# Two transformer layers with attention and sorted mixture-of-experts feed-forward

A Trainium2 kernel in raw Bass, and a series of changes to it. Each change is traced through the code, then its result is given.

The kernel keeps 1024 rows of 256 values in `xr` as eight tiles of 128 rows and runs two layers on five hand-written engine programs ordered by semaphores. In each layer Vector normalises the rows and routes them; Vector and Pool build one-hot slots in `amat`, `eq4` and `bmat`, and the Tensor engine's `place` matmuls turn these into token indices and weights for 48 or 64 expert tiles. Pool then gathers rows by indirect DMA, the Tensor engine runs the expert matmuls with the expert number held in registers, Scalar and Vector apply the gate, and SP stores the sorted rows. Between these steps `project` writes the attention inputs of each tile alternately to PSUM banks 4–5 and 6–7, counted by `qkv_done` and `qkv_read`. Layer 0's head-by-head attention follows its expert tiles, and the rows of `xr` are stored at the end.

## The inputs

The reference program's inputs, by name, type and shape:

~~~text
L0_attn_x: float32 [4, 256, 256]
L0_attn_Wq: float32 [256, 256]
L0_attn_Wk: float32 [256, 256]
L0_attn_Wv: float32 [256, 256]
L0_attn_Wo: float32 [256, 256]
L0_ffn_router_weight: float32 [16, 256]
L0_ffn_router_bias: float32 [16]
L0_ffn_gate_up_proj: float32 [16, 256, 512]
L0_ffn_gate_up_proj_bias: float32 [16, 512]
L0_ffn_down_proj: float32 [16, 256, 256]
L0_ffn_down_proj_bias: float32 [16, 256]
L1_attn_Wqk: float32 [256, 256]
L1_attn_bqk: float32 [256]
L1_attn_Wv: float32 [256, 256]
L1_attn_bv: float32 [256]
L1_attn_Wu: float32 [256, 256]
L1_attn_bu: float32 [256]
L1_attn_Wo: float32 [256, 256]
L1_attn_bo: float32 [256]
L1_attn_ln_g: float32 [256]
L1_attn_ln_b: float32 [256]
L1_ffn_router_w: float32 [256, 32]
L1_ffn_w_gate: float32 [32, 256, 96]
L1_ffn_w_up: float32 [32, 256, 96]
L1_ffn_w_down: float32 [32, 96, 256]
L1_ffn_ws_gate: float32 [256, 512]
L1_ffn_ws_up: float32 [256, 512]
L1_ffn_ws_down: float32 [512, 256]
~~~

## The kernel

This version passes the check below. Parts that the changes do not touch are left out, as marked.

~~~python
import concourse.bass as bass
from concourse import mybir
from contextlib import ExitStack
P = 128
D = 256
KD = D // P
TOK = 1024
NTT = TOK // P
TOPK = 4
HEADS, DH = 16, 16
BATCH, SEQ = 4, 256
HALF = 8
MASKED = 1.0e30
E0, F0 = 16, 256
E1, F1 = 32, 96
SH = 512
LIMIT, ALPHA = 7.0, 1.702
EPS = 1e-5
def tiles_needed(experts):
    n = TOK * TOPK // P + experts - 1
    return -(-n // 4) * 4
NT0, NT1 = tiles_needed(E0), tiles_needed(E1)
C_ID, C_IOTA, C_TOK, C_MASK, C_TRI, C_BD, C_COS, C_SIN, C_PMOD, C_END = (
# ... lines 24 to 45 left out
def build_program(nc, x, consts, wqkv0, wo0, wr0, rb0, gub0, dnb0, gu0, dn0,
                  wqvu1, b768, wo1, lnrow, bo1, wr1, gu1, dn1, wsgu, wsdn, out):
    f32, f32r, bf16, i32, u32 = mybir.dt.float32, mybir.dt.float32r, mybir.dt.bfloat16, mybir.dt.int32, mybir.dt.uint32
    ALU, ACT, AX = mybir.AluOpType, mybir.ActivationFunctionType, mybir.AxisListType
    ctx = ExitStack()
    with ctx:
        def sb(name, shape, dt=f32):
            return ctx.enter_context(nc.sbuf_tensor(name, shape, dt))
        def sem(name):
            return ctx.enter_context(nc.semaphore(name))
        xn_dram = [nc.dram_tensor(f"xn_rows{n}", (TOK, D), f32, kind="Internal").ap() for n in (0, 1)]
        ys_dram = [nc.dram_tensor(f"sorted_rows{n}", (nt * P, D), f32, kind="Internal").ap()
# ... lines 58 to 118 left out
        oTs = xn[:, 4:6, :]
        fsum = til[:, 4608:5120].rearrange("p (t n) -> p t n", t=2)
        ftanh = xn[:, 0:2, :]
        fsil = xn[:, 2:4, :]
        shg = big[:, 6144:10240].rearrange("p (h m t) -> p h m t", h=2, m=4)
        shs = til[:, 2048:3072].rearrange("p (s t) -> p s t", s=2)
        a1T = til[:, 3072:3584].rearrange("p (s k t) -> p s k t", s=2, k=KD)
        fbuf = til[:, 3584:4096].rearrange("p (s n) -> p s n", s=2)
        fsig = til[:, 512:1024].rearrange("p (s n) -> p s n", s=2)
        rou = sb("rou", [P, 3584])
        oh = rou[:, 0:512].bitcast(bf16)
        sl4 = rou[:, 512:1536]
        eq4 = sl4.rearrange("p (s k n) -> p s k n", s=4, k=TOPK)
        amat = rou[:, 1536:3584].rearrange("p (s k n) -> p s k n", s=4, k=TOPK)
        bmat = til[:, 2048:4096].rearrange("p (s k n) -> p s k n", s=4, k=TOPK)
        cg = rou[:, 0:2048].rearrange("p (s k n) -> p s k n", s=2, k=TOPK)
        csum0 = til[:, 4096:4608]
        csum = rou[:, 2048:2560]
        vst = rou[:, 2048:3072].rearrange("p (s t h d) -> p s t h d", s=2, t=2, h=HALF)
        cf = rou[:, 2560:3072].rearrange("p (s n) -> p s n", s=2)
        rtmp = rou[:, 3072:3584].rearrange("p (w h d) -> p w h d", w=2, d=DH)
        gub_f, dnb_f, bsp = til[0:96, 0:512], til[0:96, 512:768], til[0:96, 768:1024].bitcast(bf16)
        f1r = big[:, 0:2048].rearrange("p (t n) -> p t n", t=NTT)
        a1r = big[:, 2048:4096].rearrange("p (t n) -> p t n", t=NTT)
        qexp = big[:, 4096:6144].rearrange("p (t n) -> p t n", t=NTT)
        bnst = sb("bnst", [P, NTT, 6])
        mv = sb("mv", [P, NTT, 2])
# ... lines 146 to 165 left out
        gidx = sb("gidx", [P, NT1], u32)
        wtile = sb("wtile", [P, NT1])
        texcol = sb("texcol", [P, 1])
        texi = sb("texi", [P, NT1], i32)
        selc = sb("selc", [96, NT0], bf16)
        idxs = sb("idxs", [P, 4], u32)
        idx4 = sb("idx4", [P, 2, TOPK], u32)
        stk = sb("stk", [P, 2, 2, SEQ])
        mxs = sb("mxs", [P, 4, 2])
        rec = sb("rec", [P, 2, HALF])
        ps = ctx.enter_context(nc.psum_tensor("ps", [P, 8, 512], f32))
        psf = ps[:, :, :].rearrange("p b n -> p (b n)")
        s_x = [sem(f"x_in{h}") for h in range(2)]
        s_cst, s_wr, s_bias, s_wqkv, s_wo0, s_w0, s_w1, s_wqvu1, s_small1, s_tab1 = map(sem, (
            "cst_in", "wr_in", "bias_in", "wqkv_in", "wo_in", "experts0_in", "experts1_in", "wqvu1_in",
            "small1_in", "tables1_in"))
        s_cbf = sem("casts_done")
        s_bsp = sem("bias_split_done")
        s_pool = sem("pool_chain")
        s_dve = sem("dve_chain")
        s_out = sem("out_stored")
        class Layer:
            def __init__(self, n):
                self.n, self.E, self.F, self.NT = n, (E0, E1)[n], (F0, F1)[n], (NT0, NT1)[n]
                self.KF, self.FP = -(-self.F // P), min(self.F, P)
                self.xnT = (xnT0, xnT1)[n]
                self.wr = (wr0_sb, wr1_sb)[n]
# ... lines 193 to 234 left out
        L = [Layer(0), Layer(1)]
# ... lines 236 to 250 left out
        def ge(eng, s, v):
            if not isinstance(v, int) or v > 0:
                eng.wait_ge(s, v)
        def run_steps(eng, total, body, first, rounds, stages):
# ... lines 255 to 271 left out
            for u in range(first + body * rounds, total + max(lags)):
                step(u, None)
        def run_tiles(eng, s, stages, rows=()):
            def slot4(work):
                return lambda t, j: work(t, j % 4)
            body = 8 if s.n else 4
            tile_stages = [(lag, every, slot4(work)) for lag, every, work in stages]
            run_steps(eng, s.NT, body, 8, (s.NT - 8) // body, tile_stages + (list(rows) if s.n else []))
        def run_heads(eng, stages):
            run_steps(eng, BATCH * HEADS, HEADS, 12, BATCH - 1, stages)
        block = ctx.enter_context(nc.Block())
        @block.sync
        def _(sp):
            x_rows = x.rearrange("(t p) d -> p t d", p=P)
            for h, t in enumerate((slice(0, 4), slice(4, 8))):
                sp.dma_start(xr[:, t, :], x_rows[:, t, :]).then_inc(s_x[h], 16)
            sp.dma_start(cst[:, :], consts).then_inc(s_cst, 16)
            sp.dma_start(wr0_sb[:, :, :], wr0).then_inc(s_wr, 16)
            sp.dma_start(rb0_sb[:, :], rb0.partition_broadcast(P)).then_inc(s_wr, 16)
            for j in range(3):
                sp.dma_start(gub_f[32 * j:32 * j + E0, :], gub0).then_inc(s_bias, 16)
                sp.dma_start(dnb_f[32 * j:32 * j + E0, :], dnb0).then_inc(s_bias, 16)
            sp.dma_start(wqkv_sb[:, :, :], wqkv0).then_inc(s_wqkv, 16)
            def load_experts0(c):
                e = slice(c * 4, c * 4 + 4)
                sp.dma_start(gu0_sb.rearrange("p (e n) -> p e n", e=E0)[:, e, :], gu0[:, e, :]).then_inc(s_w0, 16)
                sp.dma_start(dn0_sb.rearrange("p (e n) -> p e n", e=E0)[:, e, :], dn0[:, e, :]).then_inc(s_w0, 16)
            load_experts0(0)
            load_experts0(1)
            def store_xn(s):
                for i in range(NTT):
                    sp.wait_ge(s.xn_ready, i + 1)
                    sp.dma_start(xn_dram[s.n][i * P:(i + 1) * P, :], xn[:, i, :]).then_inc(s.xn_stored, 16)
            def store_tiles(s):
                rows = ys_dram[s.n].rearrange("(t p) d -> t p d", p=P)
                with sp.Fori(0, s.NT // 4) as g:
                    for j in range(4):
                        t = g * 4 + j
                        sp.wait_ge(s.y_ready, t + 1)
                        sp.dma_start(rows[t], ybuf[:, j, :]).then_inc(s.y_stored[j], 16)
            store_xn(L[0])
            load_experts0(2)
            load_experts0(3)
            sp.dma_start(wo0_sb[:, :, :], wo0).then_inc(s_wo0, 16)
            sp.dma_start(wr1_sb[:, :, :], wr1).then_inc(s_small1, 16)
            sp.dma_start(b768_sb[:, :], b768.partition_broadcast(P)).then_inc(s_small1, 16)
            sp.dma_start(lnb_sb[:, :], lnrow[1:2, :].partition_broadcast(P)).then_inc(s_small1, 16)
            sp.wait_ge(L[0].qkv_done, NTT)
            sp.dma_start(wqkv_sb[:, :, :], wqvu1).then_inc(s_wqvu1, 16)
            store_tiles(L[0])
            sp.wait_ge(L[0].y_done, NT0)
            for c in range(8):
                sp.wait_ge(s_f, c + 1)
                e = slice(c * 4, c * 4 + 4)
                sp.dma_start(gu1_sb.rearrange("p (e n) -> p e n", e=E1)[:, e, :], gu1[:, e, :]).then_inc(s_w1, 16)
                sp.dma_start(dn1_sb.rearrange("p (e n) -> p e n", e=E1)[:, e, :], dn1[:, e, :]).then_inc(s_w1, 16)
            sp.dma_start(wsgu_sb, wsgu).then_inc(s_tab1, 16)
            sp.dma_start(wsdn_sb, wsdn).then_inc(s_tab1, 16)
            sp.dma_start(wo1_sb, wo1).then_inc(s_tab1, 16)
            sp.dma_start(lng_sb, lnrow[0:1, :].partition_broadcast(P)).then_inc(s_tab1, 16)
            sp.dma_start(bo1_sb, bo1.partition_broadcast(P)).then_inc(s_tab1, 16)
            store_xn(L[1])
            store_tiles(L[1])
            for i in range(NTT):
                sp.wait_ge(L[1].g_done, i + 1)
                sp.dma_start(out[i * P:(i + 1) * P, :], xr[:, i, :]).then_inc(s_out, 16)
            sp.wait_ge(s_out, 16 * NTT)
        @block.gpsimd
        def _(po):
            chain = [0]
            def link(ins):
                chain[0] += 1
                ins.then_inc(s_pool, 1)
                po.wait_ge(s_pool, chain[0])
            held = po.alloc_register("held")
            po.reg_mov(held, 0)
            def here():
                po.reg_add(held, held, 0)
            def onehots(s):
                for i in range(NTT):
                    po.wait_ge(s.eq_ready, i + 1)
                    eq = eq4[:, i % 4, :, 0:s.NT]
                    po.tensor_tensor(bmat[:, i % 4, :, s.NT:2 * s.NT], eq, wtop[:, i, :].unsqueeze(2).broadcast_to([P, TOPK, s.NT]), ALU.mult)
                    po.tensor_tensor(bmat[:, i % 4, :, 0:s.NT], eq, tokid[:, i:i + 1].unsqueeze(2).broadcast_to([P, TOPK, s.NT]), ALU.mult)\
                      .then_inc(s.ab_ready, 1)
            def gather_tiles(s):
                ge(po, s.xn_stored, 16 * NTT)
                po.wait_ge(s.idx_ready, 1)
                def one(t, j):
                    if not isinstance(t, int) or t >= 4:
                        po.wait_ge(s.xgT_done, t - 3)
                    po.tensor_copy(idxs[:, j:j + 1], gidx[:, bass.ds(t, 1)]).then_inc(s.icol, 1)
                    po.wait_ge(s.icol, t + 1)
                    here()
                    po.indirect_dma_start(xg[:, j, :], None, xn_dram[s.n],
                                          bass.IndirectOffsetOnAxis(ap=idxs[:, j:j + 1], axis=0))\
                      .then_inc(s.xg_full[j], 16)
                def four(g):
                    for j in range(4):
                        one(g * 4 + j, j)
                four(0)
                mixed = BATCH if s.n == 0 else 0
                if s.n == 0:
                    po.memset(vst[:, :, :, :, DH:DH + 1], 1.0)
                    po.memset(vst[:, :, :, :, DH + 1:], 0.0)
                    po.wait_ge(s.qkv_read, 2 * NTT)
                    here()
                    with po.Fori(0, mixed) as g:
                        four(g * 2 + 1)
                        rotate(g * 2, 0, g * 2)
                        four(g * 2 + 2)
                        rotate(g * 2 + 1, 1, g * 2 + 1)
                with po.Fori(0, s.NT // 4 - 1 - 2 * mixed) as g:
                    four(g + 1 + 2 * mixed)
            def rotate(i, tt, n):
# ... lines 387 to 389 left out
                def wide(a, lo, hi):
                    return a[:, :, lo:hi].unsqueeze(2).broadcast_to([P, 2, HEADS, hi - lo])
                po.tensor_tensor(rtmp[:, :, :, 0:half], raw[:, :, :, half:DH], wide(st, 0, half), ALU.mult).then_inc(s_rst, 1)
                po.tensor_tensor(rtmp[:, :, :, half:DH], raw[:, :, :, 0:half], wide(st, half, DH), ALU.mult).then_inc(s_rst, 1)
                po.wait_ge(s_rst, n * 3 + 2)
                here()
                po.tensor_tensor(raw, raw, wide(ct, 0, DH), ALU.mult).then_inc(s_rst, 1)
                po.wait_ge(s_rst, n * 3 + 3)
                here()
# ... lines 399 to 403 left out
                po.wait_ge(s.icol4, i + 1)
                here()
                for k in range(TOPK):
                    po.indirect_dma_start(cg[:, j, k, :], None, ys_dram[s.n],
                                          bass.IndirectOffsetOnAxis(ap=idx4[:, j, k:k + 1], axis=0))\
                      .then_inc(s.cg_full[j], 16)
            def tiles_stored(s):
                for j in range(4):
                    po.wait_ge(s.y_stored[j], 16 * (s.NT // 4))
            link(po.memset(gub_bf[:, :], 0.0))
            link(po.memset(dnb_bf[:, :], 0.0))
            po.wait_ge(s_bias, 96)
            po.wait_ge(s_dve, 1)
            for full, part, n in ((gub_f, gub_bf, 2 * F0), (dnb_f, dnb_bf, D)):
                for j in range(3):
                    rows = slice(32 * j, 32 * j + E0)
                    for m in range(j):
                        link(po.tensor_tensor(bsp[rows, 0:n], full[rows, :], ones_e[rows, 0:1].broadcast_to([E0, n]), ALU.mult))
                        link(po.tensor_tensor(full[rows, :], full[rows, :], bsp[rows, 0:n], ALU.subtract))
                    link(po.tensor_tensor(part[rows, :], full[rows, :], ones_e[rows, 0:1].broadcast_to([E0, n]), ALU.mult))
            po.engine_nop().then_inc(s_bsp, 1)
            onehots(L[0])
            gather_tiles(L[0])
            def one(shape):
                a = ones_e[:, 0:1]
                for _ in shape[2:]:
                    a = a.unsqueeze(1)
                return a.broadcast_to(shape)
            def split(b, j):
                if not isinstance(b, int):
                    po.wait_ge(s_stkT, b * 8 + 4 * j - 4)
                    here()
                raw = [qk_raw[:, bass.ds(b * 2 + tt, 1), :].rearrange("p o (w h d) -> p (o w) h d", w=2, d=DH)
                       [:, :, HALF * j:HALF * (j + 1), :] for tt in range(2)]
                def places(tt, w, part):
                    a = parts[j][:, tt, w, :, :]
                    if w == 0:
                        return a.rearrange("p h (r c d) -> p h r c d", r=2, c=2)[:, :, :, part, :]
                    return a.rearrange("p h (c r d) -> p h c r d", r=2, c=2)[:, :, part, :, :]
                def twice(a):
                    return a.unsqueeze(2).broadcast_to([P, HALF, 2, DH])
# ... lines 445 to 455 left out
            def values(b, j):
# ... lines 457 to 459 left out
                po.tensor_tensor(vst[:, j, :, :, 0:DH], v_rows[:, bass.ds(b * 2, 2), HALF * DH * j:HALF * DH * (j + 1)]
                                 .rearrange("p t (h d) -> p t h d", d=DH), one([P, 2, HALF, DH]), ALU.mult).then_inc(s_vst, 1)
            def fetch(b, j):
                po.tensor_copy(idx4[:, j, :], slotu[0][:, bass.ds(b * 2 * TOPK + j * TOPK, TOPK)]).then_inc(L[0].icol4, 1)
# ... lines 464 to 514 left out
        def _(ac):
            ac.wait_ge(s_dve, 1)
            ac.activation(rstd[:, 0:1], ones_e[:, 0:1], ACT.Sqrt)
            def norm_and_turn(s):
# ... lines 519 to 525 left out
            def top_exp(s):
                ac.wait_ge(s.wexp_in, 1)
                ac.activation(wraw[:, :, :], wraw[:, :, :], ACT.Exp).then_inc(s.wexp_out, 1)
            def tiles(s):
                ac.wait_ge(s.idx_ready, 1)
                def turn(t, j):
                    ac.wait_ge(s.xgT_done, t + 1)
                    if not isinstance(t, int) or t >= 2:
                        ac.wait_ge(s.gu_done, t - 1)
                    ac.activation(xgT[:, j % 2, :, :], ps[:, j % 2, 0:D].rearrange("p (k t) -> p k t", k=KD), ACT.Copy)\
                      .then_inc(s.xgT_ready, 1)
                def gate(t, j):
                    if s.n == 0:
                        ac.wait_ge(s.g_ready, t + 1)
                        ac.activation(sig[:, j % 2, 0:s.F], gbuf[:, j % 2, :], ACT.Sigmoid, scale=ALPHA)\
                          .then_inc(s.sig_ready, 1)
                    else:
                        ac.wait_ge(s.gu_done, t + 1)
                        if not isinstance(t, int) or t >= 2:
                            ac.wait_ge(s.h_ready, t - 1)
                        ac.activation(sig[:, j % 2, 0:s.F], ps[:, 2 + j % 2, 0:s.F], ACT.Sigmoid)\
                          .then_inc(s.sig_ready, 1)
                def weigh(t, j):
                    ac.wait_ge(s.y_done, t + 1)
                    if not isinstance(t, int) or t >= 4:
                        ac.wait_ge(s.y_stored[j], (t - j) * 4)
                    ac.activation(ybuf[:, j, :], ps[:, 6 + j % 2, 0:D], ACT.Copy, scale=wtile[:, bass.ds(t, 1)])\
                      .then_inc(s.y_ready, 1)
                def row_sigmoid(i, j):
                    ac.wait_ge(s_z, i * 3 + 3)
                    if not isinstance(i, int) or i >= 1:
                        ac.wait_ge(s_rowm, i)
                    ac.activation(rowsig, rows1[:, 1:3, bass.ds(i, 1), :].rearrange("p w o n -> p (w o) n"), ACT.Sigmoid)\
                      .then_inc(s_e, 1)
                if s.n == 1:
                    ac.wait_ge(s.xn_stored, 16 * NTT)
                run_tiles(ac, s, [(0, 1, turn), (1, 1, gate), (3, 1, weigh)], [(3, 8, row_sigmoid)])
# ... lines 563 to 573 left out
            def stack(n, j):
                ac.wait_ge(s_stkT, n + 1)
                ac.activation(stk[:, j % 2, :, :].bitcast(f32r), ps[:, 0, :].rearrange("p (w t) -> p w t", w=2), ACT.Copy)                  .then_inc(s_stk, 1)
# ... lines 577 to 584 left out
            def turned0(n, j):
                ac.wait_ge(s_oT, n + 1)
                ac.activation(oTs[:, j, :], ps[:, 7, 0:SEQ], ACT.Copy).then_inc(s_oTr, 1)
            def gate_tanh(b, j):
                ac.wait_ge(s_f, b * 2 + 2)
                ac.activation(ftanh, fsum, ACT.Tanh, scale=0.5).then_inc(s_fe, 1)
# ... lines 591 to 638 left out
        def _(pe):
            now = [pe.alloc_register(f"expert_now{j}") for j in range(4)]
            before = [pe.alloc_register(f"expert_before{j}") for j in range(4)]
            def turn_and_route(s):
                pe.wait_ge(s_cst, 16)
                pe.wait_ge(s_wr if s.n == 0 else s_small1, 32 if s.n == 0 else 48)
                for i in range(NTT + 1):
                    if i < NTT:
# ... lines 647 to 657 left out
                mm.then_inc(s.logits_done, 1)
            def project(s, i):
                if i == 0:
                    if s.n == 0:
                        pe.wait_ge(s_wqkv, 16)
                    else:
                        pe.wait_ge(s_wqvu1, 16)
                if i >= 2:
                    pe.wait_ge(s.qkv_read, (i - 1) * (2 if s.n == 0 else 1))
                b0 = 4 + 2 * (i % 2)
                for n0, n1 in ((0, 512), (512, 768)):
                    for k in range(KD):
                        mm = pe.matmul(psf[:, b0 * 512 + n0:b0 * 512 + n1], s.xnT[:, k, i * P:(i + 1) * P],
                                       wqkv_sb[:, k, n0:n1], start=(k == 0), stop=(k == KD - 1))
                mm.then_inc(s.qkv_done, 1)
            def rank(s):
                pe.wait_ge(s.m_ready, 1)
                pe.wait_ge(s_cbf, 4)
                cnt = mcnt[:, 0:NTT * s.E].rearrange("p (t e) -> p t e", e=s.E)
                out3 = ps[:, 3, 0:NTT * s.E].rearrange("p (t e) -> p t e", e=s.E)
                pe.matmul(out3, tri_bf[:, :], cnt, start=True, stop=False)
                for j in range(NTT - 1):
                    n = NTT - 1 - j
                    pe.matmul(out3[:, j + 1:NTT, :], ones_bf[:, :], cnt[:, j, :].unsqueeze(1).broadcast_to([P, n, s.E]),
                              start=False, stop=(j == NTT - 2))
                for j in range(NTT):
                    mm = pe.matmul(ps[:, 3, 256:256 + s.E], ones_bf[:, :], cnt[:, j, :], start=(j == 0), stop=(j == NTT - 1))
                mm.then_inc(s.rank_done, 1)
            def tile_experts(s):
                pe.wait_ge(s.tex_ready, 1)
                pe.matmul(ps[:, 3, 384:384 + P], texcol[:, :].broadcast_to([P, P]), ident, start=True, stop=True).then_inc(s.tex_rows, 1)
            def place(s, i):
                pe.wait_ge(s.ab_ready, i + 1)
                for k in range(TOPK):
                    mm = pe.matmul(ps[:, 2, 0:2 * s.NT], amat[:, i % 4, k, :], bmat[:, i % 4, k, 0:2 * s.NT],
                                   start=(i == 0 and k == 0), stop=(i == NTT - 1 and k == TOPK - 1))
                mm.then_inc(s.ab_used, 1)
            def tiles(s):
                pe.wait_ge(s.idx_ready, 1)
                pe.wait_ge(s.qkv_read, NTT * (2 if s.n == 0 else 1))
                if s.n == 0:
                    pe.wait_ge(s_w0, 128)
                    pe.wait_ge(s_bsp, 1)
                else:
                    pe.wait_ge(s_w1, 256)
                    pe.wait_ge(s_tab1, 80)
                gu, dn = ((gu0_sb, dn0_sb), (gu1_sb, dn1_sb))[s.n]
                def experts(g, j):
                    if not isinstance(g, int) or g > 0:
                        for a, b in zip(before, now):
                            pe.reg_mov(a, b)
                    pe.load(now, texi[0:1, bass.ds(g * 4, 4)])
                def turn(t, j):
                    pe.wait_ge(s.xg_full[j], (t + (4 - j)) * 4)
                    if not isinstance(t, int) or t >= 2:
                        pe.wait_ge(s.xgT_ready, t - 1)
                    for k in range(KD):
                        mm = pe.transpose(ps[:, j % 2, k * P:(k + 1) * P], xg[:, j, k * P:(k + 1) * P], ident)
                    mm.then_inc(s.xgT_done, 1)
                def up(t, j):
                    e = pe.snap(now[j], min_val=0, max_val=s.E - 1)
                    if not isinstance(t, int) or t >= 2:
                        pe.wait_ge(s.h_ready, t - 1)
                    b0, w = 2 + j % 2, 2 * s.F
                    if s.n == 0:
                        pe.matmul(ps[:, b0, 0:w], selc[:, bass.ds(t, 1)].broadcast_to([96, P]), gub_bf[:, :],
                                  start=True, stop=False)
                    pe.wait_ge(s.xgT_ready, t + 1)
                    for k in range(KD):
                        mm = pe.matmul(ps[:, b0, 0:w], xgT[:, j % 2, k, :], gu[:, bass.ds(e * (KD * w) + k * w, w)],
                                       start=(s.n == 1 and k == 0), stop=(k == KD - 1))
                    mm.then_inc(s.gu_done, 1)
                def turn_h(t, j):
                    pe.wait_ge(s.h_ready, t + 1)
                    if not isinstance(t, int) or t >= 2:
                        pe.wait_ge(s.hT_ready, t - 1)
                    for k in range(s.KF):
                        mm = pe.transpose(ps[0:s.FP, 4 + j % 2, k * P:(k + 1) * P], hbuf[:, j % 2, k * s.FP:(k + 1) * s.FP], ident)
                    mm.then_inc(s.hT_done, 1)
                def down(t, j):
                    e = pe.snap((now if j == 0 else before)[j], min_val=0, max_val=s.E - 1)
                    if not isinstance(t, int) or t >= 2:
                        pe.wait_ge(s.y_ready, t - 1)
                    if s.n == 0:
                        pe.matmul(ps[:, 6 + j % 2, 0:D], selc[:, bass.ds(t, 1)].broadcast_to([96, P]), dnb_bf[:, :],
                                  start=True, stop=False)
                    pe.wait_ge(s.hT_ready, t + 1)
                    for k in range(s.KF):
                        mm = pe.matmul(ps[:, 6 + j % 2, 0:D], hT[0:s.FP, j % 2, k, :],
                                       dn[0:s.FP, bass.ds(e * (s.KF * D) + k * D, D)],
                                       start=(s.n == 1 and k == 0), stop=(k == s.KF - 1))
                    mm.then_inc(s.y_done, 1)
                run_tiles(pe, s, [(0, 1, turn), (1, 1, up), (0, 4, experts), (2, 1, turn_h), (3, 1, down)])
            turn_and_route(L[0])
            project(L[0], 0)
            project(L[0], 1)
            rank(L[0])
            for i in range(2, 4):
                project(L[0], i)
            tile_experts(L[0])
            for i in range(NTT):
                place(L[0], i)
            for i in range(4, NTT):
                project(L[0], i)
            tiles(L[0])
            pe.wait_ge(L[0].y_ready, NT0)
            pe.wait_ge(s_wo0, 16)
            pe.sem_inc(s_pv, 1)
            def stack_ready(n, j):
                pe.wait_ge(s_hl, n + 1)
            def turn_stack(n, j):
                if not isinstance(n, int) or n >= 1:
                    pe.wait_ge(s_stk, n)
                half, h = j // 4, 2 * (j % 4)
                for tt in range(2):
                    q, k = (parts[half][:, tt, w, h:h + 2, :].rearrange("p h n -> p (h n)") for w in range(2))
                    pe.transpose(ps[:, 0, tt * P:(tt + 1) * P], q, ident)
                    mm = pe.transpose(ps[:, 0, SEQ + tt * P:SEQ + (tt + 1) * P], k, ident)
                mm.then_inc(s_stkT, 1)
            def stack_in(n, j):
                pe.wait_ge(s_stk, n + 1)
            def scores(h, j):
# ... lines 780 to 786 left out
                pe.matmul(bank[:, P:3 * P], q[:, P:2 * P], k[:, :], start=True, stop=False)
                pe.matmul(bank[:, 2 * P:3 * P], ident_bf[:, :], mask_bf[:, :], start=False, stop=True).then_inc(s_sc, 1)
            def turn_probs(h, j):
                if isinstance(h, int) and h >= BATCH * HEADS - 2:
# ... lines 791 to 794 left out
            def values_in(n, j):
                pe.wait_ge(s_vst, n + 1)
# ... lines 797 to 804 left out
            def residual_read(b, j):
                pe.wait_ge(s_s, b + 1)
# ... lines 807 to 827 left out
                           (1, HALF, values_in), (1, 1, attend), (26, HEADS, residual_read), (10, HALF, turn_back),
                           (12, HALF, turn_rows), (22, HEADS, project0)])
            pe.wait_ge(s_s, BATCH)
            turn_and_route(L[1])
            project(L[1], 0)
            project(L[1], 1)
            rank(L[1])
            for i in range(2, 5):
                project(L[1], i)
            tile_experts(L[1])
            for i in range(NTT):
                place(L[1], i)
            for i in range(5, NTT):
                project(L[1], i)
            tiles(L[1])
            pe.wait_ge(L[1].y_ready, NT1)
            def shared_up(h):
                for m in range(4):
                    n = 4 * h + m
                    if n >= 2:
                        pe.wait_ge(s_shr, n - 1)
                    for w in range(2):
                        for k in range(KD):
                            mm = pe.matmul(ps[:, n % 2 + 2 * w, :], wsgu_sb[:, k, w * SH + m * P:w * SH + (m + 1) * P],
                                           L[1].xnT[:, k, h * 512:(h + 1) * 512], start=(k == 0), stop=(k == KD - 1))
# ... lines 853 to 911 left out
                                       start=(k == 0), stop=(k == KD - 1))
                    mm.then_inc(s_wo1, 1)
        @block.vector
        def _(ve):
            chain = [0]
            def link(ins):
                chain[0] += 1
                ins.then_inc(s_dve, 1)
                ve.wait_ge(s_dve, chain[0])
            def normalise(s):
                if s.n == 0:
                    for i in range(NTT):
                        if i % 4 == 0:
                            ve.wait_ge(s_x[i // 4], 16)
                        ins = ve.bn_stats(bnst[:, i, :], xr[:, i, :])
                    link(ins)
                for i in range(NTT):
                    ins = ve.bn_aggr(mv[:, i, :], bnst[:, i, :])
                link(ins)
                ve.tensor_scalar(sd[:, :], mv[:, :, 1], EPS, None, ALU.add).then_inc(s.ve_ready, 1)
                if s.n == 0:
                    ve.wait_ge(s_cst, 16)
                    for dst, c in ((ident_bf, C_ID), (mask_bf, C_MASK), (tri_bf, C_TRI)):
                        ve.tensor_copy(dst[:, :], cst[:, c:c + P]).then_inc(s_cbf, 1)
                ve.wait_ge(s.sd_ready, 1)
                link(ve.reciprocal(rstd[:, :], sd[:, :]))
                for i in range(NTT):
                    ve.tensor_scalar(xn[:, i, :], xr[:, i, :], mv[:, i, 0:1], rstd[:, i:i + 1], ALU.subtract, ALU.mult)\
                      .then_inc(s.xn_ready, 1)
            def route(s):
                E, NT = s.E, s.NT
                lg = lgt[:, 0:NTT * E].rearrange("p (t e) -> p t e", e=E)
                ohv = oh[:, 0:NTT * TOPK * E].rearrange("p (t k e) -> p t k e", t=NTT, e=E) if NTT * TOPK * E <= 1024 else None
                s4 = sl4[:, 0:NTT * TOPK * E].rearrange("p (t k e) -> p t k e", t=NTT, e=E)
                if s.n == 0:
                    ve.wait_ge(s_wr, 32)
                ve.wait_ge(s.logits_done, 1)
                out_l = ps[:, 2, 0:NTT * E].rearrange("p (t e) -> p t e", e=E)
# ... lines 950 to 981 left out
                link(ve.tensor_tensor(s4, ohv, lg.unsqueeze(2).broadcast_to([P, NTT, TOPK, E]), ALU.mult))
                link(ve.tensor_reduce(slotf[:, :], s4.rearrange("p t k e -> p (t k) e"), AX.X, ALU.add))
                ve.tensor_copy(slotu[s.n][:, :], slotf[:, :])
                link(ve.tensor_copy(sloti[:, :], slotf[:, :]))
                ve.tensor_scalar(tq[:, :], sloti[:, :], 7, None, ALU.arith_shift_right)
                link(ve.tensor_scalar(sloti[:, :], sloti[:, :], P - 1, None, ALU.bitwise_and))
                ve.tensor_copy(tqf[:, :], tq[:, :])
                link(ve.tensor_copy(smf[:, :], sloti[:, :]))
                link(ve.tensor_scalar(nts[:, 0:E], enda[:, 0:E], 1.0 / P, tokid[:, 0:1], ALU.mult, ALU.is_le))
                link(ve.tensor_reduce(texcol[:, :], nts[:, 0:E], AX.X, ALU.add))
                ve.tensor_scalar(texcol[:, :], texcol[:, :], float(E - 1), None, ALU.min).then_inc(s.tex_ready, 1)
                for i in range(NTT):
                    if i >= 4:
                        ve.wait_ge(s.ab_used, i - 3)
                    pick = slice(i * TOPK, (i + 1) * TOPK)
                    ve.tensor_tensor(amat[:, i % 4, :, :], iota.unsqueeze(1).broadcast_to([P, TOPK, P]),
                                     smf[:, pick].unsqueeze(2).broadcast_to([P, TOPK, P]), ALU.is_equal)
                    ve.tensor_tensor(eq4[:, i % 4, :, 0:NT], iota[:, 0:NT].unsqueeze(1).broadcast_to([P, TOPK, NT]),
                                     tqf[:, pick].unsqueeze(2).broadcast_to([P, TOPK, NT]), ALU.is_equal).then_inc(s.eq_ready, 1)
                ve.wait_ge(s.tex_rows, 1)
                ve.tensor_copy(texi[:, 0:NT], ps[:, 3, 384:384 + NT])
                if s.n == 0:
                    link(ve.tensor_scalar(selc[:, :], ps[0:96, 3, 384:384 + NT], pmod[0:96, :], None, ALU.is_equal))
                ve.wait_ge(s.ab_used, NTT)
                link(ve.tensor_copy(gidx[:, 0:NT], ps[:, 2, 0:NT]))
                ve.tensor_copy(wtile[:, 0:NT], ps[:, 2, NT:2 * NT]).then_inc(s.idx_ready, 1)
            def tiles(s):
                F = s.F
                def gate(t, j):
                    ve.wait_ge(s.gu_done, t + 1)
                    g, u = ps[:, 2 + j % 2, 0:F], ps[:, 2 + j % 2, F:2 * F]
                    if s.n == 0:
                        ve.tensor_scalar(gbuf[:, j % 2, :], g, LIMIT, None, ALU.min).then_inc(s.g_ready, 1)
                        ve.tensor_scalar(ubuf[:, j % 2, :], u, LIMIT, -LIMIT, ALU.min, ALU.max).then_inc(s.u_ready, 1)
                        ve.wait_ge(s.u_ready, t + 1)
                        ve.scalar_tensor_tensor(out=ubuf[:, j % 2, :], in0=ubuf[:, j % 2, :], scalar=1.0, in1=gbuf[:, j % 2, :],
                                                op0=ALU.add, op1=ALU.mult).then_inc(s.h1_ready, 1)
                        ve.wait_ge(s.h1_ready, t + 1)
                        ve.wait_ge(s.sig_ready, t + 1)
                    else:
                        ve.wait_ge(s.sig_ready, t + 1)
                        ve.tensor_tensor(gbuf[:, j % 2, 0:F], sig[:, j % 2, 0:F], g, ALU.mult).then_inc(s.h1_ready, 1)
                        ve.wait_ge(s.h1_ready, t + 1)
                    if not isinstance(t, int) or t >= 2:
                        ve.wait_ge(s.hT_done, t - 1)
                    if s.n == 0:
                        ve.tensor_tensor(hbuf[:, j % 2, :], ubuf[:, j % 2, :], sig[:, j % 2, :], ALU.mult).then_inc(s.h_ready, 1)
                    else:
                        ve.tensor_tensor(hbuf[:, j % 2, 0:F], gbuf[:, j % 2, 0:F], u, ALU.mult).then_inc(s.h_ready, 1)
                def turned(t, j):
                    ve.wait_ge(s.hT_done, t + 1)
                    if not isinstance(t, int) or t >= 2:
                        ve.wait_ge(s.y_done, t - 1)
                    ve.tensor_copy(hT[0:s.FP, j % 2, 0:s.KF, :],
                                   ps[0:s.FP, 4 + j % 2, 0:s.KF * P].rearrange("p (k t) -> p k t", t=P)).then_inc(s.hT_ready, 1)
                def row_bias(w):
                    def work(i, j):
                        row = rows1[:, w, bass.ds(i, 1), :].rearrange("p o n -> p (o n)")
                        ve.tensor_tensor(row, row, b768_sb[:, w * D:(w + 1) * D], ALU.add).then_inc(s_z, 1)
                    return work
                def row_silu(i, j):
                    ve.wait_ge(s_e, i + 1)
                    vu = rows1[:, 1:3, bass.ds(i, 1), :].rearrange("p w o n -> p (w o) n")
                    ve.tensor_tensor(vu, vu, rowsig, ALU.mult).then_inc(s_rowm, 1)
                if s.n == 1:
                    ve.wait_ge(s.qkv_read, NTT)
                run_tiles(ve, s, [(3, 1, turned), (1, 1, gate)],
                          [(0, 8, row_bias(0)), (1, 8, row_bias(1)), (2, 8, row_bias(2)), (5, 8, row_silu)])
            link(ve.memset(ones_e[:, :], 1.0))
            ve.memset(ones_bf[:, :], 1.0).then_inc(s_cbf, 1)
            normalise(L[0])
            route(L[0])
# ... lines 1054 to 1058 left out
            def probs_turned(h, j):
                ve.wait_ge(s_pT, h + 1)
                ve.tensor_copy(prT[:, j % 2, :], ps[:, 3 + j % 2, 0:3 * P]).then_inc(s_pTr, 1)
            def attended(n, j):
                ve.wait_ge(s_pv, n + 2)
                ve.tensor_copy(otb, ps[:, 5 + j, :]).then_inc(s_otr, 1)
            def scale_rows(n, j):
# ... lines 1066 to 1069 left out
                ve.tensor_tensor(ost.rearrange("p t (h d) -> p t h d", d=DH), o[:, :, :, 0:DH],
                                 rec[:, :, :].unsqueeze(3).broadcast_to([P, 2, HALF, DH]), ALU.mult).then_inc(s_on, 1)
            def gate0(b, j):
                ve.wait_ge(s_fe, b + 1)
                ve.scalar_tensor_tensor(out=fsil, in0=ftanh, scalar=1.0, in1=fsum, op0=ALU.add, op1=ALU.mult).then_inc(s_sil, 1)
            def residual(b, j):
                ve.wait_ge(s_sil, b + 1)
                ve.wait_ge(s_wo, b + 1)
                ve.scalar_tensor_tensor(out=fsil, in0=fsil, scalar=0.5, in1=ps[:, 7, :].rearrange("p (t n) -> p t n", t=2),
                                        op0=ALU.mult, op1=ALU.mult).then_inc(s_s, 1)
                ve.wait_ge(s_s, b + 1)
                rows = xr[:, bass.ds(b * 2, 2), :]
                ve.tensor_tensor(rows, rows, fsil, ALU.add).then_inc(s_x1, 1)
            def row_stats(b, j):
                ve.wait_ge(s_x1, b + 1)
                for tt in range(2):
                    ve.bn_stats(bnst[:, bass.ds(b * 2 + tt, 1), :].rearrange("p o n -> p (o n)"),
                                xr[:, bass.ds(b * 2 + tt, 1), :].rearrange("p o n -> p (o n)")).then_inc(s_x1n, 1)
            run_heads(ve, [(-2, 1, smallest), (0, 1, probs_turned), (HALF, HALF, attended), (10, HALF, scale_rows),
                           (19, HEADS, gate0), (22, HEADS, residual), (23, HEADS, row_stats)])
# ... lines 1090 to 1099 left out
            def shared(h, m):
                n = 4 * h + m
                ve.wait_ge(s_shsig, n + 1)
                link(ve.tensor_tensor(shs[:, n % 2, :], shs[:, n % 2, :], ps[:, n % 2, :], ALU.mult))
                ve.tensor_tensor(shg[:, h, m, :], shs[:, n % 2, :], ps[:, 2 + n % 2, :], ALU.mult).then_inc(s_shr, 1)
            for m in range(4):
                shared(0, m)
            for b in range(BATCH + 1):
                if b < BATCH:
# ... lines 1109 to 1111 left out
                    ve.tensor_tensor(kvb[:, b % 2, :, :], ps[:, 6 + b % 2, 0:D].rearrange("p (g n) -> p g n", g=2),
                                     bdiag.unsqueeze(1).broadcast_to([P, 2, P]), ALU.mult).then_inc(s_kvr, 1)
                if b >= 1:
                    ve.wait_ge(s_a1, b)
# ... lines 1116 to 1125 left out
            def norm_gate(i):
                link(ve.tensor_scalar(a1r[:, i, :], a1r[:, i, :], mv[:, i, 0:1], rstd[:, i:i + 1], ALU.subtract, ALU.mult))
                link(ve.tensor_tensor(a1r[:, i, :], a1r[:, i, :], lng_sb, ALU.mult))
                link(ve.tensor_tensor(a1r[:, i, :], a1r[:, i, :], lnb_sb[:, :], ALU.add))
                ve.tensor_tensor(a1r[:, i, :], a1r[:, i, :], u1r[:, i, :], ALU.mult).then_inc(s_a1n, 1)
            for m in range(4):
                norm_gate(m)
                shared(1, m)
            for i in range(NTT + 2):
# ... lines 1135 to 1140 left out
                if 1 <= i <= NTT:
                    ve.wait_ge(L[1].fsig_ready, i)
                    ve.tensor_tensor(f1r[:, i - 1, :], f1r[:, i - 1, :], fsig[:, (i - 1) % 2, :], ALU.mult).then_inc(s_gate1, 1)
                if i >= 2:
                    q = i - 2
# ... lines 1146 to 1150 left out
                    link(ve.tensor_tensor(row, row, f1r[:, q, :], ALU.mult))
                    ve.tensor_tensor(xr[:, q, :], xr[:, q, :], row, ALU.add).then_inc(L[1].g_done, 1)
def kernel(**inputs):
    import numpy as np
    import concourse.bacc as bacc
    from concourse.bass_utils import run_bass_kernel_spmd
    a = {k: np.asarray(v) for k, v in inputs.items()}
    def rows(w):
        return np.ascontiguousarray(w.reshape(-1, P, w.shape[-1]).transpose(1, 0, 2))
    def experts(w):
        e, h, n = w.shape
        p = min(h, P)
        return np.ascontiguousarray(w.reshape(e, h // p, p, n).transpose(2, 0, 1, 3).reshape(p, e, -1))
    def apart(w):
        return np.concatenate([w[..., ::2], w[..., 1::2]], axis=-1)
# ... lines 1166 to 1189 left out
    args = [nc.dram_tensor("in_" + k, v.shape, mybir.dt.from_np(v.dtype), kind="ExternalInput").ap() for k, v in arrays.items()]
    args.append(nc.dram_tensor("out", (TOK, D), mybir.dt.float32, kind="ExternalOutput").ap())
# ... lines 1192 to 1195 left out
~~~

## The check

Each version is built for the chip and then run in the instruction-level simulator with its race detector on. The run must end, and the outputs must be finite and agree with the reference within bounds. A version can fail by a data race (a PSUM bank conflict among them), a semaphore race, a deadlock, NaN or inf, wrong values, a read of memory that it has not written, or a refusal by the build. The simulator fills memory that was never written with NaN and refuses most reads of bytes that still belong to an earlier tile.

## Change 1, to the kernel above

~~~diff
--- before.py
+++ after.py
@@ -128,9 +128,9 @@
         rou = sb("rou", [P, 3584])
         oh = rou[:, 0:512].bitcast(bf16)
         sl4 = rou[:, 512:1536]
-        eq4 = sl4.rearrange("p (s k n) -> p s k n", s=4, k=TOPK)
-        amat = rou[:, 1536:3584].rearrange("p (s k n) -> p s k n", s=4, k=TOPK)
-        bmat = til[:, 2048:4096].rearrange("p (s k n) -> p s k n", s=4, k=TOPK)
+        eq4 = sl4[:, 0:512].rearrange("p (s k n) -> p s k n", s=2, k=TOPK)
+        amat = rou[:, 1536:2560].rearrange("p (s k n) -> p s k n", s=2, k=TOPK)
+        bmat = rou[:, 2560:3584].rearrange("p (s k n) -> p s k n", s=2, k=TOPK)
         cg = rou[:, 0:2048].rearrange("p (s k n) -> p s k n", s=2, k=TOPK)
         csum0 = til[:, 4096:4608]
         csum = rou[:, 2048:2560]
@@ -350,9 +350,9 @@
             def onehots(s):
                 for i in range(NTT):
                     po.wait_ge(s.eq_ready, i + 1)
-                    eq = eq4[:, i % 4, :, 0:s.NT]
-                    po.tensor_tensor(bmat[:, i % 4, :, s.NT:2 * s.NT], eq, wtop[:, i, :].unsqueeze(2).broadcast_to([P, TOPK, s.NT]), ALU.mult)
-                    po.tensor_tensor(bmat[:, i % 4, :, 0:s.NT], eq, tokid[:, i:i + 1].unsqueeze(2).broadcast_to([P, TOPK, s.NT]), ALU.mult)\
+                    eq = eq4[:, i % 2, :, 0:s.NT]
+                    po.tensor_tensor(bmat[:, i % 2, :, s.NT:2 * s.NT], eq, wtop[:, i, :].unsqueeze(2).broadcast_to([P, TOPK, s.NT]), ALU.mult)
+                    po.tensor_tensor(bmat[:, i % 2, :, 0:s.NT], eq, tokid[:, i:i + 1].unsqueeze(2).broadcast_to([P, TOPK, s.NT]), ALU.mult)\
                       .then_inc(s.ab_ready, 1)
             def gather_tiles(s):
                 ge(po, s.xn_stored, 16 * NTT)
@@ -689,7 +689,7 @@
             def place(s, i):
                 pe.wait_ge(s.ab_ready, i + 1)
                 for k in range(TOPK):
-                    mm = pe.matmul(ps[:, 2, 0:2 * s.NT], amat[:, i % 4, k, :], bmat[:, i % 4, k, 0:2 * s.NT],
+                    mm = pe.matmul(ps[:, 2, 0:2 * s.NT], amat[:, i % 2, k, :], bmat[:, i % 2, k, 0:2 * s.NT],
                                    start=(i == 0 and k == 0), stop=(i == NTT - 1 and k == TOPK - 1))
                 mm.then_inc(s.ab_used, 1)
             def tiles(s):
@@ -752,7 +752,7 @@
             project(L[0], 0)
             project(L[0], 1)
             rank(L[0])
-            for i in range(2, 4):
+            for i in range(2, 5):
                 project(L[0], i)
             tile_experts(L[0])
             for i in range(NTT):
@@ -837,7 +837,9 @@
             tile_experts(L[1])
             for i in range(NTT):
                 place(L[1], i)
-            for i in range(5, NTT):
+                if i == 3:
+                    project(L[1], 5)
+            for i in (6, 7):
                 project(L[1], i)
             tiles(L[1])
             pe.wait_ge(L[1].y_ready, NT1)
@@ -991,12 +993,12 @@
                 link(ve.tensor_reduce(texcol[:, :], nts[:, 0:E], AX.X, ALU.add))
                 ve.tensor_scalar(texcol[:, :], texcol[:, :], float(E - 1), None, ALU.min).then_inc(s.tex_ready, 1)
                 for i in range(NTT):
-                    if i >= 4:
-                        ve.wait_ge(s.ab_used, i - 3)
+                    if i >= 2:
+                        ve.wait_ge(s.ab_used, i - 1)
                     pick = slice(i * TOPK, (i + 1) * TOPK)
-                    ve.tensor_tensor(amat[:, i % 4, :, :], iota.unsqueeze(1).broadcast_to([P, TOPK, P]),
+                    ve.tensor_tensor(amat[:, i % 2, :, :], iota.unsqueeze(1).broadcast_to([P, TOPK, P]),
                                      smf[:, pick].unsqueeze(2).broadcast_to([P, TOPK, P]), ALU.is_equal)
-                    ve.tensor_tensor(eq4[:, i % 4, :, 0:NT], iota[:, 0:NT].unsqueeze(1).broadcast_to([P, TOPK, NT]),
+                    ve.tensor_tensor(eq4[:, i % 2, :, 0:NT], iota[:, 0:NT].unsqueeze(1).broadcast_to([P, TOPK, NT]),
                                      tqf[:, pick].unsqueeze(2).broadcast_to([P, TOPK, NT]), ALU.is_equal).then_inc(s.eq_ready, 1)
                 ve.wait_ge(s.tex_rows, 1)
                 ve.tensor_copy(texi[:, 0:NT], ps[:, 3, 384:384 + NT])
~~~

The change cuts the `eq4`, `amat` and `bmat` rings from four slots to two, moves `bmat` into `rou`, and rearranges the `project` calls around `place` in both layers. Two things are to be checked: whether each slot of `eq4`, `amat` and `bmat` is rewritten only after its last reader, and whether the `project(L[0], i)` calls cover each tile exactly once, in step with `qkv_done` and `qkv_read`.

Two slots of 4 × 64 and 4 × 128 columns put `eq4` at `rou` 512–1024, `amat` at 1536–2560 and `bmat` at 2560–3584, with no overlap. From pass 2 Vector waits for `ab_used` of `i - 1`, which `place(s, i - 2)` raises after reading `amat` and `bmat`. That call itself waited for `ab_ready` of `i - 1`, so Pool had read the `eq4` slot. Pool rewrites `bmat` only after the next `eq_ready`. The rings hold.

The layer 0 calls are 0, 1, then `range(2, 5)`, and after the `place` loop still `range(4, NTT)`. Tile 4 is projected twice, each time with `b0` = 4. The first call raises `qkv_done` to 5, which releases the read of bank 4. The second waits for `qkv_read` of (4 − 1) × 2 = 6, the reads of tiles 0 to 2, which the first call already had. The `tex_ready` and `ab_ready` waits between them follow routing work, not that read. The Trainium skill, "PSUM — Partial Sum Buffer", says that a Tensor write and another engine's read of one bank and quadrant are not arbitrated. Here nothing orders them.

Verdict: it fails with a data race.

Result: the version failed with a data race.

~~~text
PsumBankConflict: PSUM bank conflict (core 0): PE WRITE(ps) and the earlier Activation READ(ps) both use PSUM bank 4, partitions 0-31, and nothing orders them: the earlier instruction is Activation instruction #20 and engine PE is only synchronized with Activation instructions through #17. Two engines may not access one 2048-byte PSUM bank within the same 32-partition quadrant at the same time, reads included and whether or not their bytes overlap (here partitions 0-127 on Activation and 0-127 on PE): the bank is one single-ported RAM per partition and the hardware does not arbitrate. On trn2 the NEFF runs to completion and NRT reports TRAINIUM_NC_ERROR_TYPE_PSUM_COLLISION (NRT_EXEC_COMPLETED_WITH_ERR, code 1004), a colliding read can return corrupted data and a colliding Activation or DVE write is mostly dropped; measured for every pairing of a PE write, an Activation read or write and a DVE read or write in one block, clean across quadrants and across banks. Order the two with a semaphore wait, or put them on different banks. (neuron-cc's scheduler fences such pairs, in a pass concourse does not run; Tile serializes the accesses to each PSUM bank.)
[cut]
~~~

## Change 2, to the kernel above

~~~diff
--- before.py
+++ after.py
@@ -128,9 +128,9 @@
         rou = sb("rou", [P, 3584])
         oh = rou[:, 0:512].bitcast(bf16)
         sl4 = rou[:, 512:1536]
-        eq4 = sl4.rearrange("p (s k n) -> p s k n", s=4, k=TOPK)
-        amat = rou[:, 1536:3584].rearrange("p (s k n) -> p s k n", s=4, k=TOPK)
-        bmat = til[:, 2048:4096].rearrange("p (s k n) -> p s k n", s=4, k=TOPK)
+        eq4 = sl4[:, 0:512].rearrange("p (s k n) -> p s k n", s=2, k=TOPK)
+        amat = rou[:, 1536:2560].rearrange("p (s k n) -> p s k n", s=2, k=TOPK)
+        bmat = rou[:, 2560:3584].rearrange("p (s k n) -> p s k n", s=2, k=TOPK)
         cg = rou[:, 0:2048].rearrange("p (s k n) -> p s k n", s=2, k=TOPK)
         csum0 = til[:, 4096:4608]
         csum = rou[:, 2048:2560]
@@ -175,9 +175,8 @@
         rec = sb("rec", [P, 2, HALF])
         ps = ctx.enter_context(nc.psum_tensor("ps", [P, 8, 512], f32))
         psf = ps[:, :, :].rearrange("p b n -> p (b n)")
-        s_x = [sem(f"x_in{h}") for h in range(2)]
-        s_cst, s_wr, s_bias, s_wqkv, s_wo0, s_w0, s_w1, s_wqvu1, s_small1, s_tab1 = map(sem, (
-            "cst_in", "wr_in", "bias_in", "wqkv_in", "wo_in", "experts0_in", "experts1_in", "wqvu1_in",
+        s_cst, s_x, s_wr, s_bias, s_wqkv, s_wo0, s_w0, s_w1, s_wqvu1, s_small1, s_tab1 = map(sem, (
+            "cst_in", "x_in", "wr_in", "bias_in", "wqkv_in", "wo_in", "experts0_in", "experts1_in", "wqvu1_in",
             "small1_in", "tables1_in"))
         s_cbf = sem("casts_done")
         s_bsp = sem("bias_split_done")
@@ -283,8 +282,8 @@
         @block.sync
         def _(sp):
             x_rows = x.rearrange("(t p) d -> p t d", p=P)
-            for h, t in enumerate((slice(0, 4), slice(4, 8))):
-                sp.dma_start(xr[:, t, :], x_rows[:, t, :]).then_inc(s_x[h], 16)
+            for t in (slice(0, 4), slice(4, 8)):
+                sp.dma_start(xr[:, t, :], x_rows[:, t, :]).then_inc(s_x, 16)
             sp.dma_start(cst[:, :], consts).then_inc(s_cst, 16)
             sp.dma_start(wr0_sb[:, :, :], wr0).then_inc(s_wr, 16)
             sp.dma_start(rb0_sb[:, :], rb0.partition_broadcast(P)).then_inc(s_wr, 16)
@@ -350,9 +349,9 @@
             def onehots(s):
                 for i in range(NTT):
                     po.wait_ge(s.eq_ready, i + 1)
-                    eq = eq4[:, i % 4, :, 0:s.NT]
-                    po.tensor_tensor(bmat[:, i % 4, :, s.NT:2 * s.NT], eq, wtop[:, i, :].unsqueeze(2).broadcast_to([P, TOPK, s.NT]), ALU.mult)
-                    po.tensor_tensor(bmat[:, i % 4, :, 0:s.NT], eq, tokid[:, i:i + 1].unsqueeze(2).broadcast_to([P, TOPK, s.NT]), ALU.mult)\
+                    eq = eq4[:, i % 2, :, 0:s.NT]
+                    po.tensor_tensor(bmat[:, i % 2, :, s.NT:2 * s.NT], eq, wtop[:, i, :].unsqueeze(2).broadcast_to([P, TOPK, s.NT]), ALU.mult)
+                    po.tensor_tensor(bmat[:, i % 2, :, 0:s.NT], eq, tokid[:, i:i + 1].unsqueeze(2).broadcast_to([P, TOPK, s.NT]), ALU.mult)\
                       .then_inc(s.ab_ready, 1)
             def gather_tiles(s):
                 ge(po, s.xn_stored, 16 * NTT)
@@ -689,7 +688,7 @@
             def place(s, i):
                 pe.wait_ge(s.ab_ready, i + 1)
                 for k in range(TOPK):
-                    mm = pe.matmul(ps[:, 2, 0:2 * s.NT], amat[:, i % 4, k, :], bmat[:, i % 4, k, 0:2 * s.NT],
+                    mm = pe.matmul(ps[:, 2, 0:2 * s.NT], amat[:, i % 2, k, :], bmat[:, i % 2, k, 0:2 * s.NT],
                                    start=(i == 0 and k == 0), stop=(i == NTT - 1 and k == TOPK - 1))
                 mm.then_inc(s.ab_used, 1)
             def tiles(s):
@@ -752,12 +751,14 @@
             project(L[0], 0)
             project(L[0], 1)
             rank(L[0])
-            for i in range(2, 4):
+            for i in range(2, 5):
                 project(L[0], i)
             tile_experts(L[0])
             for i in range(NTT):
                 place(L[0], i)
-            for i in range(4, NTT):
+                if i == 3:
+                    project(L[0], 5)
+            for i in (6, 7):
                 project(L[0], i)
             tiles(L[0])
             pe.wait_ge(L[0].y_ready, NT0)
@@ -837,7 +838,9 @@
             tile_experts(L[1])
             for i in range(NTT):
                 place(L[1], i)
-            for i in range(5, NTT):
+                if i == 3:
+                    project(L[1], 5)
+            for i in (6, 7):
                 project(L[1], i)
             tiles(L[1])
             pe.wait_ge(L[1].y_ready, NT1)
@@ -922,7 +925,7 @@
                 if s.n == 0:
                     for i in range(NTT):
                         if i % 4 == 0:
-                            ve.wait_ge(s_x[i // 4], 16)
+                            ve.wait_ge(s_x, 16 * (i // 4 + 1))
                         ins = ve.bn_stats(bnst[:, i, :], xr[:, i, :])
                     link(ins)
                 for i in range(NTT):
@@ -991,12 +994,12 @@
                 link(ve.tensor_reduce(texcol[:, :], nts[:, 0:E], AX.X, ALU.add))
                 ve.tensor_scalar(texcol[:, :], texcol[:, :], float(E - 1), None, ALU.min).then_inc(s.tex_ready, 1)
                 for i in range(NTT):
-                    if i >= 4:
-                        ve.wait_ge(s.ab_used, i - 3)
+                    if i >= 2:
+                        ve.wait_ge(s.ab_used, i - 1)
                     pick = slice(i * TOPK, (i + 1) * TOPK)
-                    ve.tensor_tensor(amat[:, i % 4, :, :], iota.unsqueeze(1).broadcast_to([P, TOPK, P]),
+                    ve.tensor_tensor(amat[:, i % 2, :, :], iota.unsqueeze(1).broadcast_to([P, TOPK, P]),
                                      smf[:, pick].unsqueeze(2).broadcast_to([P, TOPK, P]), ALU.is_equal)
-                    ve.tensor_tensor(eq4[:, i % 4, :, 0:NT], iota[:, 0:NT].unsqueeze(1).broadcast_to([P, TOPK, NT]),
+                    ve.tensor_tensor(eq4[:, i % 2, :, 0:NT], iota[:, 0:NT].unsqueeze(1).broadcast_to([P, TOPK, NT]),
                                      tqf[:, pick].unsqueeze(2).broadcast_to([P, TOPK, NT]), ALU.is_equal).then_inc(s.eq_ready, 1)
                 ve.wait_ge(s.tex_rows, 1)
                 ve.tensor_copy(texi[:, 0:NT], ps[:, 3, 384:384 + NT])
~~~

The change halves the `eq4`, `amat` and `bmat` rings, moves `bmat` into `rou`, puts `project` of tile 5 among the `place` calls, and merges the two `s_x` semaphores into one. Two things are to be checked: whether `s_x` at 16 proves that `xr[:, 0:4, :]` has landed, and whether `project(s, 5)` can pass its `qkv_read` wait while later `place` calls are outstanding.

SP issues two loads back to back, into `xr[:, 0:4, :]` and `xr[:, 4:8, :]`, and both now end in `.then_inc(s_x, 16)`. Each spans 128 partitions, so each runs on 16 DMA engines that finish on their own and add 1 apiece. Vector's first wait is `ve.wait_ge(s_x, 16 * (i // 4 + 1))` with `i` = 0, which is 16. Eight increments from the first load and eight from the second also make 16. The Trainium skill, "DMA: Bandwidth & Descriptors", gives this case: with two DMAs in flight on one semaphore, the later one's early engine completions can fill the count. So 16 does not say whose bytes landed, and `bn_stats` on tiles 0 to 3 may read rows still in flight. Only the wait for 32 is unambiguous, and it comes after four of those reads.

The `project` calls are in order: 0 to 4, 5 after `place(s, 3)`, then 6 and 7. Tile 5 waits for the reads of tiles 0 to 3, all projected before the first `place`. The fault is the shared `s_x`, whose first wait two different loads can satisfy.

Verdict: it fails with a semaphore race.

Result: the version failed with a semaphore race.

~~~text
SemaphoreRace: DVE (I-4400) waits for semaphore $101 x_in >= 16, which can be met by SP (I-52) (incremented it to 16) and also by SP (I-53) (incremented it to 32): on hardware the wait may pass after either.
~~~

## Change 3, to the kernel above

~~~diff
--- before.py
+++ after.py
@@ -128,9 +128,9 @@
         rou = sb("rou", [P, 3584])
         oh = rou[:, 0:512].bitcast(bf16)
         sl4 = rou[:, 512:1536]
-        eq4 = sl4.rearrange("p (s k n) -> p s k n", s=4, k=TOPK)
-        amat = rou[:, 1536:3584].rearrange("p (s k n) -> p s k n", s=4, k=TOPK)
-        bmat = til[:, 2048:4096].rearrange("p (s k n) -> p s k n", s=4, k=TOPK)
+        eq4 = sl4[:, 0:512].rearrange("p (s k n) -> p s k n", s=2, k=TOPK)
+        amat = rou[:, 1536:2560].rearrange("p (s k n) -> p s k n", s=2, k=TOPK)
+        bmat = rou[:, 2560:3584].rearrange("p (s k n) -> p s k n", s=2, k=TOPK)
         cg = rou[:, 0:2048].rearrange("p (s k n) -> p s k n", s=2, k=TOPK)
         csum0 = til[:, 4096:4608]
         csum = rou[:, 2048:2560]
@@ -350,9 +350,9 @@
             def onehots(s):
                 for i in range(NTT):
                     po.wait_ge(s.eq_ready, i + 1)
-                    eq = eq4[:, i % 4, :, 0:s.NT]
-                    po.tensor_tensor(bmat[:, i % 4, :, s.NT:2 * s.NT], eq, wtop[:, i, :].unsqueeze(2).broadcast_to([P, TOPK, s.NT]), ALU.mult)
-                    po.tensor_tensor(bmat[:, i % 4, :, 0:s.NT], eq, tokid[:, i:i + 1].unsqueeze(2).broadcast_to([P, TOPK, s.NT]), ALU.mult)\
+                    eq = eq4[:, i % 2, :, 0:s.NT]
+                    po.tensor_tensor(bmat[:, i % 2, :, s.NT:2 * s.NT], eq, wtop[:, i, :].unsqueeze(2).broadcast_to([P, TOPK, s.NT]), ALU.mult)
+                    po.tensor_tensor(bmat[:, i % 2, :, 0:s.NT], eq, tokid[:, i:i + 1].unsqueeze(2).broadcast_to([P, TOPK, s.NT]), ALU.mult)\
                       .then_inc(s.ab_ready, 1)
             def gather_tiles(s):
                 ge(po, s.xn_stored, 16 * NTT)
@@ -689,7 +689,7 @@
             def place(s, i):
                 pe.wait_ge(s.ab_ready, i + 1)
                 for k in range(TOPK):
-                    mm = pe.matmul(ps[:, 2, 0:2 * s.NT], amat[:, i % 4, k, :], bmat[:, i % 4, k, 0:2 * s.NT],
+                    mm = pe.matmul(ps[:, 2, 0:2 * s.NT], amat[:, i % 2, k, :], bmat[:, i % 2, k, 0:2 * s.NT],
                                    start=(i == 0 and k == 0), stop=(i == NTT - 1 and k == TOPK - 1))
                 mm.then_inc(s.ab_used, 1)
             def tiles(s):
@@ -757,7 +757,9 @@
             tile_experts(L[0])
             for i in range(NTT):
                 place(L[0], i)
-            for i in range(4, NTT):
+                if i == 3:
+                    project(L[0], 5)
+            for i in (6, 7):
                 project(L[0], i)
             tiles(L[0])
             pe.wait_ge(L[0].y_ready, NT0)
@@ -837,7 +839,9 @@
             tile_experts(L[1])
             for i in range(NTT):
                 place(L[1], i)
-            for i in range(5, NTT):
+                if i == 3:
+                    project(L[1], 5)
+            for i in (6, 7):
                 project(L[1], i)
             tiles(L[1])
             pe.wait_ge(L[1].y_ready, NT1)
@@ -991,12 +995,12 @@
                 link(ve.tensor_reduce(texcol[:, :], nts[:, 0:E], AX.X, ALU.add))
                 ve.tensor_scalar(texcol[:, :], texcol[:, :], float(E - 1), None, ALU.min).then_inc(s.tex_ready, 1)
                 for i in range(NTT):
-                    if i >= 4:
-                        ve.wait_ge(s.ab_used, i - 3)
+                    if i >= 2:
+                        ve.wait_ge(s.ab_used, i - 1)
                     pick = slice(i * TOPK, (i + 1) * TOPK)
-                    ve.tensor_tensor(amat[:, i % 4, :, :], iota.unsqueeze(1).broadcast_to([P, TOPK, P]),
+                    ve.tensor_tensor(amat[:, i % 2, :, :], iota.unsqueeze(1).broadcast_to([P, TOPK, P]),
                                      smf[:, pick].unsqueeze(2).broadcast_to([P, TOPK, P]), ALU.is_equal)
-                    ve.tensor_tensor(eq4[:, i % 4, :, 0:NT], iota[:, 0:NT].unsqueeze(1).broadcast_to([P, TOPK, NT]),
+                    ve.tensor_tensor(eq4[:, i % 2, :, 0:NT], iota[:, 0:NT].unsqueeze(1).broadcast_to([P, TOPK, NT]),
                                      tqf[:, pick].unsqueeze(2).broadcast_to([P, TOPK, NT]), ALU.is_equal).then_inc(s.eq_ready, 1)
                 ve.wait_ge(s.tex_rows, 1)
                 ve.tensor_copy(texi[:, 0:NT], ps[:, 3, 384:384 + NT])
~~~

The change cuts the `eq4`, `amat` and `bmat` rings to two slots, moves `bmat` into `rou`, and issues `project` of tile 5 after `place(s, 3)` in both layers. Two things are to be checked: whether the `project(L[0], i)` calls cover all `NTT` tiles in the order that `qkv_done` counts, and whether the `ab_used` wait protects every reused slot of `eq4`, `amat` and `bmat`.

In layer 0 the Tensor engine calls `project` for 0 and 1, then for `range(2, 4)`, which is 2 and 3, then for 5 after `place(L[0], 3)`, then for 6 and 7. Tile 4 is missing, so seven calls raise `qkv_done` to 7. The waits inside them pass: 8 for tile 5, 10 for tile 6 and 12 for tile 7, against two reads for each counted tile.

The Tensor engine then enters `tiles(L[0])` and stops at `pe.wait_ge(s.qkv_read, NTT * (2 if s.n == 0 else 1))`, which is 16. Seven tiles give 14. The last two reads need an eighth `qkv_done`, which only a `project(L[0], ...)` call could add, and none is left in its program. SP stands at `sp.wait_ge(L[0].qkv_done, NTT)`, Pool at `po.wait_ge(s.qkv_read, 2 * NTT)`, and Vector's `gate` waits for `gu_done`, which `up` raises behind the stopped wait.

The rings are sound: `ab_used` of `i - 1` means that `place(s, i - 2)` has read its slot, and that call had waited for Pool's `ab_ready`. The missing tile alone leaves these engines waiting on each other without end.

Verdict: it deadlocks.

Result: the version deadlocked.

~~~text
DeadlockException: Deadlock detected!
simulate(): machine quiescent with 10 timeline(s) still parked — deadlock:
  The program has branches, so an instruction said to be still to come may never run.
  Core 0: ACT is stuck at I-1186 (Activation, kernel.py:567): projected0 (Sem123) is 7 and must be >= 8. Everything found on this core that adds to it has run; PE I-2127 (Matmult, kernel.py:670) is the last in program order.
  Core 0: SP is stuck at I-93 (DMACopy, kernel.py:320): projected0 (Sem123) is 7 and must be >= 8. Everything found on this core that adds to it has run; PE I-2127 (Matmult, kernel.py:670) is the last in program order.
[cut]
~~~

## Change 4, to the kernel above

~~~diff
--- before.py
+++ after.py
@@ -761,7 +761,6 @@
                 project(L[0], i)
             tiles(L[0])
             pe.wait_ge(L[0].y_ready, NT0)
-            pe.wait_ge(s_wo0, 16)
             pe.sem_inc(s_pv, 1)
             def stack_ready(n, j):
                 pe.wait_ge(s_hl, n + 1)
@@ -837,7 +836,9 @@
             tile_experts(L[1])
             for i in range(NTT):
                 place(L[1], i)
-            for i in range(5, NTT):
+                if i == 3:
+                    project(L[1], 5)
+            for i in (6, 7):
                 project(L[1], i)
             tiles(L[1])
             pe.wait_ge(L[1].y_ready, NT1)
~~~

The change drops the Tensor engine's wait on `s_wo0` before the layer 0 attention and moves `project(L[1], 5)` between `place(L[1], 3)` and `place(L[1], 4)`. Two things are to be checked: whether `project(L[1], 5)` can pass its `qkv_read` wait with four `place` calls outstanding, and whether the load of `wo0_sb` is ordered before its first matmul read by some remaining wait.

`project(L[1], 5)` waits for `qkv_read` of 5 − 1 = 4, the reads of tiles 0 to 3, and those tiles are projected before the first `place`. Before that first `place`, `project(L[1], 4)` waits for `qkv_read` 3, so the reader runs with all eight `place` calls outstanding, and Vector's printed one-hot loop holds no such read. Tile 5 has `b0` = 6, so its `start` clears bits in banks 6 and 7, while the open `place` group accumulates in bank 2. The calls still run 0 to 7 once each.

SP issues the `wo0_sb` load before `store_tiles(L[0])`. Each store moves 128 partitions, so it uses all 16 DMA engines. The Trainium skill, "DMA: Bandwidth & Descriptors", says that an engine's semaphore increment lands only after all its earlier writes. Scalar's `weigh` at tile 4 waits for `y_stored[0]` 16, the whole store of tile 0, since tile 4's store needs that `weigh`. So `pe.wait_ge(L[0].y_ready, NT0)`, which stays, implies that the weights have landed before any attention matmul is issued. Both places hold.

Verdict: it passes the check.

Result: the version passed the check.
